# A change to a kernel

A Trainium2 kernel in raw Bass. Each change is traced through the code before it is run; then its result is given, and at the end why.

## The inputs

From the reference program:

~~~python
kernel_name = 'mk_prb_d2_jaxref_r8_587b2d'
~~~

The reference program's inputs, by name, type and shape:

~~~text
L0_attn_query: float32 [4, 1024, 128]
L0_attn_key: float32 [4, 256, 128]
L0_attn_value: float32 [4, 256, 128]
L0_attn_in_proj_weight: float32 [384, 128]
L0_attn_out_proj_weight: float32 [128, 128]
L0_ffn_w_gate: float32 [352, 128]
L0_ffn_w_up: float32 [352, 128]
L0_ffn_w_down: float32 [128, 352]
L1_attn_Wq: float32 [128, 128]
L1_attn_Wk: float32 [128, 128]
L1_attn_Wv: float32 [128, 128]
L1_attn_Wo: float32 [128, 128]
L1_attn_bo: float32 [128]
L1_attn_Wconv: float32 [128, 128, 3]
L1_ffn_gate_w: float32 [128, 8]
L1_ffn_bias: float32 [8]
L1_ffn_up_w: float32 [8, 128, 512]
L1_ffn_up_b: float32 [8, 512]
L1_ffn_down_w: float32 [8, 512, 128]
L1_ffn_down_b: float32 [8, 128]
L1_ffn_sw_up: float32 [128, 512]
L1_ffn_sb_up: float32 [512]
L1_ffn_sw_down: float32 [512, 128]
L1_ffn_sb_down: float32 [128]
~~~

## The kernel

This version passes the check below. Parts that the changes do not touch are left out, as marked.

~~~python
from contextlib import ExitStack
import concourse.bass as bass
from concourse import mybir
ALU = mybir.AluOpType
ACT = mybir.ActivationFunctionType
F32 = mybir.dt.float32
BF16 = mybir.dt.bfloat16
F32R = mybir.dt.float32r
I32 = mybir.dt.int32
U32 = mybir.dt.uint32
AX = mybir.AxisListType
P = 128
B, T, E = 4, 1024, 128
H, D = 16, 8
TILES = B * T // P
CHUNK = 512
CHUNKS = B * T // CHUNK
CT = CHUNK // P
INNER = 352
FPB = 16
STRIDE = 3
KEYS1 = 1 + (T - STRIDE) // STRIDE + 1
EXPERTS, HID = 8, 512
HT = HID // P
GH = 4
GROUPS = H // GH
PARTS = 3
# ... lines 28 to 30 left out
EPS = 1e-5
# ... lines 32 to 35 left out
START = 1
COLUMN_US, LOAD_US, PASS_US, LANE_US, REDUCE_US, EXP_US, EXP_COLUMN_US, TAIL_US, STORE_US, LOADED_US = (
# ... lines 38 to 40 left out
BANKS = 3
BANK_USES = ("fill", "turn_max", "turn_out")
COUNTS = {
    "project": """
        xn_ready xq_steps xn_turned xnt_copied q_projected k_projected v_projected xq_turned xqt_copied
        heads_done rests_done middles_done tails_done v_copied
        q_stored0 q_stored1 k_stored0 k_stored1""",
    "ffn": """
        operand_cleared gate_up_done silu_done hidden_steps magic_done hq_ready hq_turned hqt_copied down_done y_added""",
    "attention": """
# ... lines 51 to 60 stand in the diff
        cut_done cut_stored0 cut_stored1 x_head x_tail x_turned up_done gelu_done heads_act heads_dve tails_done
        down_done sums_read y_turned rows_done pairs_added totals_added bias_added o_turned ot_copied projected
        x_added res_steps res_ready""",
}
TOPK = 2
SLOT_TILES = (B * T * TOPK - EXPERTS) // CHUNK + EXPERTS
SLOTS = SLOT_TILES * CHUNK
ROW = E + 2
# ... lines 69 to 72 left out
BATCH_CUTS = CUTS // (B - 1)
# ... lines 74 to 77 left out
def prime(eng, semaphores):
    for semaphore in semaphores.values():
        eng.sem_inc(semaphore, START)
def wait_apart(eng, semaphore, value, passed):
    eng.wait_ge(semaphore, value)
    eng.sem_inc(passed, 1)
def fp4_scales(eng, x, amax, scale, inverse, step, base, scale_free=None):
    eng.tensor_reduce(amax, x, AX.X, ALU.max, apply_absolute_value=True).then_inc(step, 1)
    eng.wait_ge(step, base + 1)
    if scale_free is not None:
        eng.wait_ge(*scale_free)
    eng.tensor_scalar(scale, amax, 1.0 / 6.0, 1e-12, ALU.mult, ALU.max).then_inc(step, 1)
# ... lines 90 to 107 left out
def moments(dve, stats, mean, var, tmp, step, base):
    n_half = P // 2
    dve.tensor_tensor(mean, stats[:, :, 1], stats[:, :, 4], ALU.add).then_inc(step, 1)
    dve.tensor_tensor(tmp, stats[:, :, 1], stats[:, :, 4], ALU.subtract).then_inc(step, 1)
    dve.tensor_tensor(var, stats[:, :, 2], stats[:, :, 5], ALU.add).then_inc(step, 1)
    dve.wait_ge(step, base + 3)
    dve.tensor_scalar(mean, mean, 0.5, None, ALU.mult).then_inc(step, 1)
    dve.scalar_tensor_tensor(tmp, tmp, 0.25, tmp, ALU.mult, ALU.mult).then_inc(step, 1)
    dve.wait_ge(step, base + 5)
    dve.scalar_tensor_tensor(var, var, 1.0 / (2 * n_half), tmp, ALU.mult, ALU.add).then_inc(step, 1)
def split_parts(pool, x, rest, parts, step, base, passed):
    pool.tensor_scalar(parts[:, 0, :], x, 1.0, 0.0, ALU.mult, ALU.add).then_inc(step, 1)
    pool.wait_ge(step, base + 1)
    pool.tensor_tensor(rest, x, parts[:, 0, :], ALU.subtract).then_inc(step, 1)
    wait_apart(pool, step, base + 2, passed)
    pool.tensor_scalar(parts[:, 1, :], rest, 1.0, 0.0, ALU.mult, ALU.add).then_inc(step, 1)
    pool.wait_ge(step, base + 3)
    pool.tensor_tensor(parts[:, 2, :], rest, parts[:, 1, :], ALU.subtract).then_inc(step, 1)
ROW_PARTS = ((0, 3), (3, 2), (5, 1))
Q_ORDER, K_ORDER = range(PARTS), range(PARTS - 1, -1, -1)
LOADS = 4 * len(ROW_PARTS)
STORES = 16 * PARTS
def store_parts(sp, where, order, parts, first, count, stored):
    for row, part in enumerate(order):
        dst = where[:, row, :, :, bass.ds(first, count)].rearrange("g d a t -> g (d a) t")
        sp.dma_start(dst, parts[:, part, :]).then_inc(stored, 16)
def load_operands(sp, sb, dram, layer, keys, b, g):
    loaded = sb["loaded"][g]
    for odd in range(2):
        r0 = PROWS * odd
        for product, n in ROW_PARTS:
            rows = slice(r0 + product * D, r0 + (product + n) * D)
            src = dram[f"q{layer}"][2 * g + odd, 0:n, :, :, bass.ds(b * T, T)].rearrange("n d a t -> (n d) a t")
            sp.dma_start(sb["qp"][g][rows, odd:GH:2, 0:T], src).then_inc(loaded, 16)
            src = dram[f"k{layer}"][2 * g + odd, PARTS - n:PARTS, :, :, bass.ds(b * keys, keys)].rearrange("n d a t -> (n d) a t")
            sp.dma_start(sb["kp"][g][rows, :, 0:keys], src).then_inc(loaded, 16)
# ... lines 144 to 150 left out
    for i, (where, rows, stored) in enumerate((("q0", Q_ORDER, "q_stored"), ("k0", K_ORDER, "k_stored"))):
# ... lines 152 to 154 left out
def first_projection(nc, io, sb, dram):
    with ExitStack() as ctx:
        def tmp(name, shape, dt=F32):
            return ctx.enter_context(nc.sbuf_tensor(name, shape, dt))
        def sem(name):
            return ctx.enter_context(nc.semaphore(name))
        def bank(name):
            return ctx.enter_context(nc.psum_tensor(name, [P, 512], F32))
# ... lines 163 to 165 left out
        stats, var, mtmp = tmp("n_stats", [P, TILES, 6]), tmp("n_var", [P, TILES]), tmp("n_tmp", [P, TILES])
        NB = CHUNK // FPB
        xn = [tmp(f"n_xn{i}", [P, CHUNK]) for i in range(2)]
        xv, xm, xq = (tmp(n, [P, CHUNK]) for n in ("n_v", "n_m", "n_xq"))
        am, sc, inv = (tmp(n, [P, NB]) for n in ("n_am", "n_sc", "n_inv"))
        xnt = tmp("n_xnt", [P, CHUNK])
        parts = qk_parts(sb)
        p_xn, p_xq, p_v, p_w = bank("n_pxn"), bank("n_pxq"), bank("n_pv"), bank("n_pw")
        p_qk = [[bank(f"n_p{name}{par}") for name in "qk"] for par in range(2)]
        w_zero, w_in, x_in, qkv_in = sem("w_zero"), sem("w_in"), [sem(f"x_in{b}") for b in range(B)], sem("qkv_in")
        stats_done, moment_steps, root_steps = sem("stats_done"), sem("moment_steps"), sem("root_steps")
# ... lines 177 to 182 left out
        BT = T // P
        s = sb["counts"]["project"]
        blocks = lambda a: a[:, :].rearrange("p (a b) -> p a b", b=FPB)
        X = sb["x"]
        block = ctx.enter_context(nc.Block())
        @block.sync
        def _(sp):
            x_view = io["x"].rearrange("b (g p) e -> p (b g) e", p=P)
            for b in range(B):
                tiles = slice(b * T // P, (b + 1) * T // P)
# ... lines 193 to 206 left out
        def _(pool):
            def root(b):
                tiles = slice(b * BT, (b + 1) * BT)
                pool.wait_ge(moment_steps, 6 * (b + 1))
                pool.tensor_scalar(var[:, tiles], var[:, tiles], 1.0, EPS, ALU.mult, ALU.add).then_inc(root_steps, 1)
                pool.wait_ge(root_steps, 2 * b + 1)
                pool.tensor_tensor(sb["rstd"][:, tiles], var[:, tiles], sb["minus_half"][:, tiles], ALU.pow)\
                    .then_inc(root_steps, 1)
# ... lines 215 to 261 left out
        def _(dve):
            def statistics(b):
                tiles = slice(b * BT, (b + 1) * BT)
# ... lines 265 to 268 left out
                moments(dve, stats[:, tiles, :], sb["mean"][:, tiles], var[:, tiles], mtmp[:, tiles], moment_steps, 6 * b)
            def normalise(n):
                if n % (BT // CT) == 0:
                    dve.wait_ge(root_steps, 2 * (n * CT // BT + 1))
                    dve.wait_ge(moment_steps, 6 * (n * CT // BT + 1))
                if n >= 2:
                    dve.wait_ge(s["xn_turned"], n - 1)
                for t in range(CT):
                    g = n * CT + t
                    dve.tensor_scalar(xn[n % 2][:, t * P:(t + 1) * P], X[:, g, :], sb["mean"][:, g:g + 1],
                                      sb["rstd"][:, g:g + 1], ALU.subtract, ALU.mult).then_inc(s["xn_ready"], 1)
# ... lines 280 to 306 left out
            def turn_xn(n):
                pe.wait_ge(s["xn_ready"], (n + 1) * CT)
                if n:
                    pe.wait_ge(s["xnt_copied"], n)
                for t in range(CT):
                    last = pe.transpose(p_xn[:, t * P:(t + 1) * P], xn[n % 2][:, t * P:(t + 1) * P], sb["ident"][:, :])
                last.then_inc(s["xn_turned"], 1)
# ... lines 314 to 320 left out
            def project(n):
                pe.wait_ge(s["xnt_copied"], n + 1)
                if n >= 2:
                    pe.wait_ge(s["tails_done"], 2 * (n - 1))
                for i, done in enumerate(("q_projected", "k_projected")):
                    pe.matmul(p_qk[n % 2][i][:, :], sb["wqkv"][:, i * E:(i + 1) * E], xnt[:, :],
                              start=True, stop=True, skip_group_check=True).then_inc(s[done], 1)
# ... lines 328 to 373 left out
            def copy_xn(n):
                act.wait_ge(s["xn_turned"], n + 1)
                if n:
                    act.wait_ge(s["v_projected"], n)
                act.activation(xnt[:, :], p_xn[:, :], ACT.Copy).then_inc(s["xnt_copied"], 1)
# ... lines 379 to 427 left out
def quantised_ffn(nc, sb, dram):
    with ExitStack() as ctx:
        def tmp(name, shape, dt=F32):
            return ctx.enter_context(nc.sbuf_tensor(name, shape, dt))
        def bank(name):
            return ctx.enter_context(nc.psum_tensor(name, [P, 512], F32))
# ... lines 434 to 543 left out
            def add(i):
                act.wait_ge(s["down_done"], START + i + 1)
                act.activation(sb["x"][:, 2 * i:2 * i + 2, :].rearrange("p a e -> p (a e)"), p_down[i % 2][:, 0:2 * P],
                               ACT.Copy).then_inc(s["y_added"], 1)
# ... lines 548 to 591 left out
class Geometry:
    def __init__(self, layer):
        self.layer = layer
        self.keys = T if layer == 0 else KEYS1
        self.key_tiles = -(-self.keys // P)
        self.fills, self.steps = [], []
# ... lines 598 to 611 left out
        for c in range(T // CHUNK):
            last_key = (c + 1) * CHUNK - 1 if layer == 0 else ((c + 1) * CHUNK - 1) // STRIDE
            reach = P if layer == 0 else P * STRIDE
            for kt in range(last_key // P + 1):
# ... lines 616 to 619 left out
                self.steps.append(dict(c=c, kt=kt, rows=min(P, self.keys - kt * P), off=off, mask=mask,
                                       first=kt == 0, last=kt == last_key // P))
        self.F, self.S = len(self.fills), len(self.steps)
        self.masked = [n for n, st in enumerate(self.steps) if st["mask"]]
        self.split = 5 if layer == 0 else 4
    def order(self):
        S, F, units = self.S, self.F, B * GROUPS
# ... lines 627 to 636 left out
        order, pe, dve, act, pool, use = [], 0, 0, 0, 0, 0
# ... lines 638 to 640 left out
        turns, outs, emptied, sums_free, before = [], [], [], 0, None
        while sums < units * S or outs:
            n, k, half = pairs // (2 * S), pairs // 2 % S, pairs % 2
            at = n + steps_share[k]
            bank = max(pe, banks[use % BANKS] + PASS_US)
# ... lines 646 to 662 left out
            if what in BANK_USES:
                mine, use = use % BANKS, use + 1
# ... lines 665 to 712 left out
def counted_before(layer):
    geo = Geometry(0)
# ... lines 715 to 721 left out
def attention(nc, io, sb, dram, layer):
    geo = Geometry(layer)
    F, S, M = geo.F, geo.S, len(geo.masked)
    v_all = sb[f"v{layer}"]
    mask_s = [sb["mask_s0"][:, :]] if layer == 0 else [sb["mask_s1"][:, r, :] for r in range(STRIDE)]
    with ExitStack() as ctx:
        def tmp(name, shape, dt=F32):
            return ctx.enter_context(nc.sbuf_tensor(f"a{layer}_{name}", shape, dt))
        def sem(name):
            return ctx.enter_context(nc.semaphore(f"a{layer}_{name}"))
# ... lines 732 to 761 left out
        def cut(pool, b, i):
            at = BATCH_CUTS * b + i
            wait_apart(pool, sb["raw_in"][i % 2], 16 * (BATCH_CUTS // 2 * b + i // 2 + 1), sb["passed"])
            wait_apart(pool, e[f"cut_stored{i % 2}"], START + 16 * (BATCH_CUTS // 2 * b + i // 2), sb["passed"])
            pool.tensor_scalar(parts[i % 2][:, 0, :], raw[i % 2][:, :], 1.0, 0.0, ALU.mult, ALU.add)\
                .then_inc(e["cut_done"], 1)
            pool.wait_ge(e["cut_done"], START + 2 * at + 1)
            pool.tensor_tensor(parts[i % 2][:, 1, :], raw[i % 2][:, :], parts[i % 2][:, 0, :].bitcast(F32), ALU.subtract)\
                .then_inc(e["cut_done"], 1)
        @block.sync
        def _(sp):
# ... lines 773 to 779 stand in the diff
                if what == "end" and layer == 0 and n < (B - 1) * GROUPS:
                    b, ends = n // GROUPS, n % GROUPS * 2 + k
                    if 2 <= ends < 2 + BATCH_CUTS:
                        cut_store(sp, b, ends - 2)
                    for i in {0: (0, 1)}.get(ends, (ends,)):
                        if i < BATCH_CUTS and ends != 1:
                            raw_load(sp, b, i)
                if what == "turn_max":
# ... lines 788 to 793 stand in the diff
                use += what in BANK_USES
        @block.gpsimd
        def _(pool):
            def stage(n):
                kt, full = geo.key_tiles, geo.keys // P
                f0 = n % GROUPS * GH * D
                v0 = n // GROUPS * kt
                dst = sb["vh"][n % 2]
                last = pool.tensor_copy(dst[:, 0:full, :, 0:D],
# ... lines 803 to 811 left out
            def zero_unseen(n, k, half):
# ... lines 813 to 815 left out
                wait_apart(pool, s["exp_done"], since["exp_done"] + 2 * (n * S + k) + half + 1, sb["passed"])
# ... lines 817 to 845 left out
        def _(pe):
# ... lines 847 to 850 left out
            def fill(n, k, use):
# ... lines 852 to 854 left out
                bank, w, nh = fresh_bank(use), f["width"], len(f["heads"])
# ... lines 856 to 892 left out
            def weigh(n, k):
# ... lines 894 to 901 left out
                for j in range(GH):
                    last = pe.matmul(p_o[VW * j:VW * (j + 1), st["off"]:CHUNK], sb["vh"][n % 2][0:st["rows"], st["kt"], j, :],
                                     probs[local % RING][0:st["rows"], j, st["off"]:CHUNK],
                                     start=st["first"], stop=st["last"], tile_position=(0, VW * j),
                                     skip_group_check=True)
# ... lines 907 to 942 left out
        def _(dve):
# ... lines 944 to 953 left out
            def tail(n, use):
                base = geo.split * n
                top = tops[n % 2]
# ... lines 957 to 959 left out
                    dve.tensor_tensor(later, later, tops_lead[n % 2][:, :, :], ALU.max).then_inc(s["split_steps"], 1)
# ... lines 961 to 968 left out
                dve.tensor_copy(top_parts[:, 1, :, :], top_rest[:, :, :]).then_inc(s["split_steps"], 1)
                dve.wait_ge(s["split_steps"], since["split_steps"] + base + 3)
                dve.tensor_tensor(top_parts[:, 2, :, :], top_rest[:, :, :], top_parts[:, 1, :, :], ALU.subtract)\
                    .then_inc(s["split_steps"], 1)
# ... lines 973 to 988 left out
            for what, n, k, part in order:
                if what == "fill":
                    fill(n, k, use)
                if what == "tail":
                    tail(n, use)
                if what == "turn_max":
                    copy_max(n, use)
                if what == "turn_out":
                    scale_out(n, k, use)
# ... lines 998 to 1008 stand in the diff
    pool.tensor_copy(sb["rows"][:, :, E:E + 1].bitcast(I32), sb["home"][:, choice, :].unsqueeze(2)).then_inc(p["rows_set"], 1)
    pool.tensor_copy(sb["rows"][:, :, E + 1:E + 2], sb["gates"][:, :, choice].unsqueeze(2)).then_inc(p["rows_set"], 1)
    pool.wait_ge(p["rows_set"], START + 2 * choice + 2)
def between_layers(nc, sb, dram):
    BT = T // P
    KT = -(-KEYS1 // P)
    with ExitStack() as ctx:
        def tmp(name, shape, dt=F32):
# ... lines 1017 to 1028 stand in the diff
        den = tmp("den", [P, BT])
        counted, spread = tmp("counted", [P, EXPERTS], I32), tmp("spread", [P, EXPERTS])
        upto, ends, base = tmp("upto", [P, EXPERTS, EXPERTS]), tmp("ends", [P, EXPERTS]), tmp("base", [P, EXPERTS])
# ... lines 1032 to 1141 stand in the diff
                pe.wait_ge(s["router_steps"], START + RS * B)
                pe.wait_ge(s["x_added"], START + CHUNKS)
                pe.matmul(p_y[:, 0:groups], sb["earlier"][:, :], sb["hot_sum"][:, :, :].rearrange("p t e -> p (t e)"),
                          start=True, stop=False, skip_group_check=True)
                for t in range(TILES):
                    later = TILES - t
                    last = pe.matmul(p_y[:, (t + 1) * EXPERTS:groups], sb["ones"][:, :],
# ... lines 1149 to 1268 stand in the diff
                ranks = p_y[:, 0:TILES * EXPERTS].rearrange("p (t e) -> p t e", e=EXPERTS)
                totals = p_y[:, TILES * EXPERTS:(TILES + 1) * EXPERTS]
                every = [P, TOPK, TILES, EXPERTS]
                dve.wait_ge(plan["ranked"], START + 1)
                dve.tensor_scalar(counted[:, :], totals, float(CHUNK - 1), None, ALU.add).then_inc(step, 1)
                dve.wait_ge(step, START + 1)
                dve.tensor_scalar(counted[:, :], counted[:, :], (1 << 31) - CHUNK, None, ALU.bitwise_and).then_inc(step, 1)
# ... lines 1276 to 1278 left out
                dve.tensor_tensor(upto[:, :, :], sb["upto"][:, :, :],
                                  spread[:, :].unsqueeze(1).broadcast_to([P, EXPERTS, EXPERTS]), ALU.mult).then_inc(step, 1)
                dve.wait_ge(step, START + 4)
                dve.tensor_reduce(ends[:, :], upto[:, :, :], AX.X, ALU.add).then_inc(step, 1)
                dve.wait_ge(step, START + 5)
                dve.tensor_tensor(base[:, :], ends[:, :], spread[:, :], ALU.subtract).then_inc(step, 1)
# ... lines 1285 to 1288 left out
                dve.tensor_tensor(place[:, :, :], ranks, base[:, :].unsqueeze(1).broadcast_to([P, TILES, EXPERTS]), ALU.add)\
                    .then_inc(step, 1)
                dve.tensor_reduce(expert_f[:, :], passed_by[:, :, :], AX.X, ALU.add).then_inc(step, 1)
                dve.wait_ge(step, START + 9)
                for i in range(TOPK):
                    dve.tensor_tensor(chosen[:, i, :, :], sb["hot"][:, i, :, :], place[:, :, :], ALU.mult).then_inc(step, 1)
                dve.tensor_scalar(sb["expert_of"][:, :], expert_f[:, :], float(EXPERTS - 1), None, ALU.min).then_inc(step, 1)
                dve.wait_ge(step, START + 12)
                dve.tensor_reduce(slot_f[:, :, :], chosen[:, :, :, :], AX.X, ALU.add).then_inc(step, 1)
# ... lines 1298 to 1306 stand in the diff
    UPS = JOBS * HT
    BEHIND = 3
    with ExitStack() as ctx:
        def tmp(name, shape, dt=F32):
            return ctx.enter_context(nc.sbuf_tensor("e_" + name, shape, dt))
        def bank(name):
            return ctx.enter_context(nc.psum_tensor("e_" + name, [P, 512], F32))
# ... lines 1314 to 1325 left out
        o_t = tmp("o_t", [P, CHUNK])
        res = [tmp(f"res{i}", [P, CT, P]) for i in range(2)]
        top, inv = tmp("top", [P, CT]), tmp("inv", [P, CT])
        p_up = [bank(f"pup{i}") for i in range(UR)]
        p_dn = [bank(f"pdn{i}") for i in range(2)]
        p_x, p_t, p_a, p_y = bank("px"), bank("pt"), bank("pa"), bank("py")
# ... lines 1332 to 1337 left out
        X = sb["x"]
# ... lines 1339 to 1355 left out
        def run(step):
            for m in range(HT * (JOBS + 1) + 1):
                step(m, m // HT, m % HT)
        @block.sync
        def _(sp):
# ... lines 1361 to 1395 left out
            for n in range(CHUNKS):
                for i in range(TOPK):
                    first = i * B * T + n * CHUNK
# ... lines 1399 to 1407 left out
        def _(pool):
# ... lines 1409 to 1423 left out
            for n in range(CHUNKS):
                pool.wait_ge(chosen_in[n // 2], 2 * 16 * TOPK)
                tiles = slice(n * CT, (n + 1) * CT)
# ... lines 1427 to 1433 left out
        def _(pe):
# ... lines 1435 to 1438 left out
            def up(m, j, h):
# ... lines 1440 to 1448 left out
                cols = slice(h * P, (h + 1) * P)
# ... lines 1450 to 1475 left out
            def turn_o(n):
                pe.wait_ge(s["ot_copied"], START + n)
                for t in range(CT):
                    last = pe.transpose(p_t[:, t * P:(t + 1) * P], sb["o"][:, n * CT + t, :], sb["ident"][:, :])
                last.then_inc(s["o_turned"], 1)
            def project(n):
                pe.wait_ge(s["ot_copied"], START + n + 1)
                pe.wait_ge(s["x_added"], START + n)
                for t in range(CT):
                    last = pe.matmul(p_a[:, t * P:(t + 1) * P], o_t[:, t * P:(t + 1) * P], sb["wo1"][:, :],
                                     start=True, stop=True)
                last.then_inc(s["projected"], 1)
# ... lines 1488 to 1586 left out
                dve.tensor_tensor(xc, xc, p_a[:, :].rearrange("p (t e) -> p t e", e=E), ALU.add).then_inc(s["x_added"], 1)
# ... lines 1588 to 1623 left out
        sb = {}
# ... lines 1625 to 1660 left out
        sb["counts"] = {stage: {n: ctx.enter_context(nc.semaphore(f"{stage}_{n}")) for n in names.split()}
                        for stage, names in COUNTS.items()}
        sb["loaded"] = [ctx.enter_context(nc.semaphore(f"loaded{g}")) for g in range(GROUPS)]
        sb["passed"] = ctx.enter_context(nc.semaphore("passed"))
        sb["later_in"] = ctx.enter_context(nc.semaphore("later_in"))
        dram = {f"{name}{layer}": nc.dram_tensor(f"{name}{layer}_parts", [2 * GROUPS, rows, D, 2, B * n], BF16,
                                                 kind="Internal").ap()
                for name, rows, layer, n in (("q", PARTS, 0, T), ("k", PARTS, 0, T),
                                             ("q", PARTS, 1, T), ("k", PARTS, 1, KEYS1))}
# ... lines 1670 to 1674 left out
            sb["v1"] = attentions.enter_context(nc.sbuf_tensor("v1", [P, B * -(-KEYS1 // P), E], F32))
# ... lines 1676 to 1678 left out
            sb["q1_parts"] = [attentions.enter_context(nc.sbuf_tensor(f"q1_kept{i}", [P, PARTS, CHUNK], BF16))
                              for i in range(2)]
# ... lines 1681 to 1692 left out
    rows = lambda v: np.ascontiguousarray(np.broadcast_to(v, (P,) + v.shape))
# ... lines 1694 to 1718 left out
~~~

## The check

Each version is built for the chip and then run in the instruction-level simulator with its race detector on. The run must end, and the outputs must be finite and agree with the reference within bounds. A version can fail by a data race, a semaphore race, a deadlock, NaN or inf, wrong values, a read of memory that it has not written, or a refusal by the build. The simulator fills memory that was never written with NaN and refuses most reads of bytes that still belong to an earlier tile. The race detector takes semaphore waits and drains, with what follows from them, as order. Queue order serves between TensorE's matmuls and transposes, except in the row-tile case below; on another engine it does not order a compute instruction's write after an earlier compute instruction's read, whatever the distance. It also counts as data races, when nothing orders them, two engines on one PSUM bank and 32-partition quadrant, reads included; two matmuls from different row tiles of one tiling mode into one bank and quadrant; and two Pool instructions in which different Q7 cores both read or both write the same 16 partitions, the cores being counted from each operand's start partition. A wait on an engine's compute instruction covers its earlier compute instructions. Most reads of SBUF or PSUM bytes last written under another tensor's name are refused, padding included.

## Change 1, to the kernel above

~~~diff
--- before.py
+++ after.py
@@ -51,10 +51,10 @@
         banks_filled banks_read split_steps maxima_stored scores_t_ready
         exp_done unseen_zeroed pv_done v_staged o_copied inverse_done""",
     "between": """
-        o_staged o_turned ot_copied projected x_added stats_done moment_steps root_steps xn_ready
-        xn_turned xnt_copied rows_kept xnt_saved q_projected q_copied split_steps q_stored logits_done conv_done
-        conv_copied k_projected k_copied v_projected v_copied k_stored router_steps sigmoid_done
-        conv_split""",
+        o_turned ot_copied projected x_added stats_done moment_steps root_steps xn_ready xn_turned xnt_copied
+        q_projected heads_done rests_done middles_done tails_done q_stored0 q_stored1 logits_done conv_done conv_copied
+        k_projected k_heads_done k_rests_done k_middles_done k_tails_done k_stored v_projected v_copied
+        router_steps sigmoid_done""",
     "plan": """
         ranked plan_steps rows_set""",
     "experts": """
@@ -773,7 +773,9 @@
             if layer == 1:
                 store_q1(sp, sb, dram, B - 1, 1)
                 store_k1(sp, sb, dram, B - 1)
-                sp.wait_ge(sb["counts"]["between"]["q_stored"], START + STORES * CHUNKS)
+                load_operands(sp, sb, dram, layer, geo.keys, 0, 1)
+                for par in range(2):
+                    sp.wait_ge(sb["counts"]["between"][f"q_stored{par}"], START + STORES * CHUNKS // 2)
                 sp.wait_ge(sb["counts"]["between"]["k_stored"], START + STORES * B)
             use = 0
             for what, n, k, part in order:
@@ -788,6 +790,8 @@
                     sp.wait_ge(s["banks_read"], read(use))
                     sp.dma_start(sb["qp"][n % GROUPS][KROWS:KROWS + PARTS, :, :].rearrange("r j t -> r (j t)"),
                                  top_rows[:, :]).then_inc(s["maxima_stored"], 16)
+                    if layer == 1 and n + 2 < GROUPS:
+                        load_operands(sp, sb, dram, layer, geo.keys, 0, n + 2)
                 if what == "next_load":
                     sp.wait_ge(s["scores_t_ready"], since["scores_t_ready"] + 2 * S * (n + 1))
                     load_operands(sp, sb, dram, layer, geo.keys, n // GROUPS + 1, n % GROUPS)
@@ -998,11 +1002,11 @@
                 use += what in BANK_USES
 def store_q1(sp, sb, dram, b, c):
     s = sb["counts"]["between"]
-    sp.wait_ge(s["split_steps"], START + 4 * (2 * b + c + 1))
-    store_parts(sp, dram["q1"], Q_ORDER, sb["q1_parts"][c], b * T + c * CHUNK, CHUNK, s["q_stored"])
+    sp.wait_ge(s["tails_done"], START + 2 * b + c + 1)
+    store_parts(sp, dram["q1"], Q_ORDER, sb["q1_parts"][c], b * T + c * CHUNK, CHUNK, s[f"q_stored{c}"])
 def store_k1(sp, sb, dram, b):
     s = sb["counts"]["between"]
-    sp.wait_ge(s["conv_split"], START + 4 * (b + 1))
+    sp.wait_ge(s["k_tails_done"], START + b + 1)
     store_parts(sp, dram["k1"], K_ORDER, sb["k1_parts"], b * KEYS1, KEYS1, s["k_stored"])
 def set_rows(pool, sb, choice):
     p = sb["counts"]["plan"]
@@ -1017,12 +1021,10 @@
             return ctx.enter_context(nc.sbuf_tensor("b_" + name, shape, dt))
         def bank(name):
             return ctx.enter_context(nc.psum_tensor("b_" + name, [P, 512], F32))
-        o_st, o_t, xn = tmp("o_st", [P, CHUNK]), tmp("o_t", [P, CHUNK]), tmp("xn", [P, CHUNK])
-        xnt = tmp("xnt", [P, T])
-        kct, kf, qf, rest = tmp("kct", [P, KEYS1]), tmp("kf", [P, KEYS1]), tmp("qf", [P, CHUNK]), tmp("rest", [P, CHUNK])
+        o_t, kct = tmp("o_t", [P, CHUNK]), tmp("kct", [P, KEYS1])
         q_parts, k_parts = sb["q1_parts"], sb["k1_parts"]
-        stats, mean, var, rstd, mtmp = (tmp("stats", [P, CT, 6]), tmp("mean", [P, CT]), tmp("var", [P, CT]),
-                                        tmp("rstd", [P, CT]), tmp("mtmp", [P, CT]))
+        stats, var, mtmp = tmp("stats", [P, TILES, 6]), tmp("var", [P, TILES]), tmp("mtmp", [P, TILES])
+        mean, rstd = sb["mean"], sb["rstd"]
         logit, sig = tmp("logit", [P, BT, EXPERTS]), tmp("sig", [P, BT, EXPERTS])
         top, where = tmp("top", [P, BT, 8]), tmp("where", [P, BT, 8], U32)
         where_f = tmp("where_f", [P, BT, 2])
@@ -1032,110 +1034,109 @@
         place, chosen = tmp("place", [P, TILES, EXPERTS]), tmp("chosen", [P, TOPK, TILES, EXPERTS])
         slot_f = tmp("slot_f", [P, TOPK, TILES])
         passed_by, expert_f = tmp("passed_by", [P, SLOT_TILES, EXPERTS]), tmp("expert_f", [P, SLOT_TILES])
-        p_t, p_y, p_xn, p_q, p_r, p_c, p_k, p_v = (bank(n) for n in "pt py pxn pq pr pc pk pv".split())
+        p_t, p_y, p_xn, p_c, p_k, p_v = (bank(n) for n in "pt py pxn pc pk pv".split())
+        p_q = [bank(f"pq{i}") for i in range(2)]
+        routed = [p_v[:, KT * P + i * BT * EXPERTS:KT * P + (i + 1) * BT * EXPERTS] for i in range(2)]
         s = sb["counts"]["between"]
         plan = sb["counts"]["plan"]
         RS = 1 + 2 * BT + 8
-        X = sb["x"]
+        X, xnt = sb["x"], sb["big"]
+        TURN, PROJECT, ADD, NORMALISE = 4, 3, 2, 1
+        steps = range(-TURN, CHUNKS + 2)
+        is_chunk = lambda n: 0 <= n < CHUNKS
+        tiles = lambda n: slice(n * CT, (n + 1) * CT)
+        cols = lambda n: slice(n * CHUNK, (n + 1) * CHUNK)
+        ended = lambda i: i // 2 - 1 if i >= 2 and i % 2 == 0 else None
+        lagged = lambda i: (i - 1) // 2 - 1 if i >= 3 and i % 2 == 1 else None
         block = ctx.enter_context(nc.Block())
-        def run(eng, chunk, batch=None):
-            with eng.Fori(0, B - 1) as b:
-                for c in range(2):
-                    chunk(2 * b + c + 1, 2 * b + c, b, c, more=True)
-                if batch:
-                    batch(b)
-            chunk(CHUNKS - 1, CHUNKS - 2, B - 1, 0)
-            chunk(None, CHUNKS - 1, B - 1, 1)
-            if batch:
-                batch(B - 1)
         @block.gpsimd
         def _(pool):
-            def root(n):
-                wait_apart(pool, s["moment_steps"], START + 6 * (n + 1), sb["passed"])
-                pool.tensor_scalar(var[:, :], var[:, :], 1.0, EPS, ALU.mult, ALU.add).then_inc(s["root_steps"], 1)
+            for n in range(CHUNKS):
+                pool.wait_ge(s["moment_steps"], START + 6 * (n + 1))
+                pool.tensor_scalar(var[:, tiles(n)], var[:, tiles(n)], 1.0, EPS, ALU.mult, ALU.add).then_inc(s["root_steps"], 1)
                 pool.wait_ge(s["root_steps"], START + 2 * n + 1)
-                pool.tensor_tensor(rstd[:, :], var[:, :], sb["minus_half"][:, 0:CT], ALU.pow)\
+                pool.tensor_tensor(rstd[:, tiles(n)], var[:, tiles(n)], sb["minus_half"][:, 0:CT], ALU.pow)\
                     .then_inc(s["root_steps"], 1)
-            def chunk(following, n, b, c, more=False):
-                if following is not None:
-                    root(following)
-                pool.wait_ge(s["q_copied"], START + n + 1)
-                wait_apart(pool, s["q_stored"], START + STORES * (2 * b), sb["passed"])
-                split_parts(pool, qf[:, :], rest[:, :], q_parts[c][:, :, :], s["split_steps"], START + 4 * n,
-                            sb["passed"])
-                pool.wait_ge(s["split_steps"], START + 4 * n + 4)
-            def batch(b):
-                pool.wait_ge(s["k_copied"], START + b + 1)
-                wait_apart(pool, s["k_stored"], START + STORES * b, sb["passed"])
-                split_parts(pool, kf[:, :], rest[:, 0:KEYS1], k_parts[:, :, :], s["conv_split"], START + 4 * b,
-                            sb["passed"])
-                pool.wait_ge(s["conv_split"], START + 4 * b + 4)
-            root(0)
-            run(pool, chunk, batch)
         @block.sync
         def _(sp):
-            store_q1(sp, sb, dram, 0, 0)
-            store_q1(sp, sb, dram, 0, 1)
-            store_k1(sp, sb, dram, 0)
-            sp.wait_ge(s["q_stored"], START + STORES * 2)
-            sp.wait_ge(s["k_stored"], START + STORES)
-            for g in range(GROUPS):
-                load_operands(sp, sb, dram, 1, KEYS1, 0, g)
-            with sp.Fori(1, B - 1) as b:
-                store_q1(sp, sb, dram, b, 0)
-                store_q1(sp, sb, dram, b, 1)
-                store_k1(sp, sb, dram, b)
-            store_q1(sp, sb, dram, B - 1, 0)
+            for b in range(B):
+                for c in range(2):
+                    if 2 * b + c < CHUNKS - 1:
+                        store_q1(sp, sb, dram, b, c)
+                if b < B - 1:
+                    store_k1(sp, sb, dram, b)
+                if b == 1:
+                    for par in range(2):
+                        sp.wait_ge(s[f"q_stored{par}"], START + STORES)
+                    sp.wait_ge(s["k_stored"], START + STORES)
+                    load_operands(sp, sb, dram, 1, KEYS1, 0, 0)
         @block.tensor
         def _(pe):
             def turn_o(n):
-                pe.wait_ge(s["o_staged"], START + n + 1)
-                pe.wait_ge(s["ot_copied"], START + n)
+                if n:
+                    pe.wait_ge(s["ot_copied"], START + n)
                 for t in range(CT):
-                    last = pe.transpose(p_t[:, t * P:(t + 1) * P], o_st[:, t * P:(t + 1) * P], sb["ident"][:, :])
+                    last = pe.transpose(p_t[:, t * P:(t + 1) * P], sb["o"][:, n * CT + t, :], sb["ident"][:, :])
                 last.then_inc(s["o_turned"], 1)
             def project(n):
                 pe.wait_ge(s["ot_copied"], START + n + 1)
-                pe.wait_ge(s["x_added"], START + n)
+                if n:
+                    pe.wait_ge(s["x_added"], START + n)
                 for t in range(CT):
                     last = pe.matmul(p_y[:, t * P:(t + 1) * P], o_t[:, t * P:(t + 1) * P], sb["wout"][:, :],
                                      start=True, stop=True)
                 last.then_inc(s["projected"], 1)
-            def chunk(following, n, b, c, more=False):
-                if following is not None:
-                    turn_o(following)
+            def turn_xn(n):
                 pe.wait_ge(s["xn_ready"], START + CT * (n + 1))
+                if n:
+                    pe.wait_ge(s["xnt_copied"], START + n)
                 for t in range(CT):
-                    last = pe.transpose(p_xn[:, t * P:(t + 1) * P], xn[:, t * P:(t + 1) * P], sb["ident"][:, :])
+                    last = pe.transpose(p_xn[:, t * P:(t + 1) * P], sb["rows"][:, n * CT + t, 0:E], sb["ident"][:, :])
                 last.then_inc(s["xn_turned"], 1)
-                if following is not None:
-                    project(following)
+            def query(n):
                 pe.wait_ge(s["xnt_copied"], START + n + 1)
-                pe.wait_ge(s["q_copied"], START + n)
-                pe.matmul(p_q[:, :], sb["wq1"][:, :], xnt[:, c * CHUNK:(c + 1) * CHUNK], start=True, stop=True)\
-                    .then_inc(s["q_projected"], 1)
-                if c == 0:
-                    pe.wait_ge(s["router_steps"], START + RS * b)
+                if n >= 2:
+                    pe.wait_ge(s["tails_done"], START + n - 1)
+                pe.matmul(p_q[n % 2][:, :], sb["wq1"][:, :], xnt[:, cols(n)], start=True, stop=True,
+                          skip_group_check=True).then_inc(s["q_projected"], 1)
+            def route(n):
+                b = n // 2
+                if b >= 2 and n % 2 == 0:
+                    pe.wait_ge(s["router_steps"], START + RS * (b - 2) + 1)
                 for t in range(CT):
-                    g = c * CT + t
-                    last = pe.matmul(p_r[:, g * EXPERTS:(g + 1) * EXPERTS], xnt[:, g * P:(g + 1) * P],
-                                     sb["gw"][:, :], start=True, stop=True)
+                    g = n % 2 * CT + t
+                    last = pe.matmul(routed[b % 2][:, g * EXPERTS:(g + 1) * EXPERTS],
+                                     xnt[:, n * CHUNK + t * P:n * CHUNK + (t + 1) * P], sb["gw"][:, :],
+                                     start=True, stop=True, skip_group_check=True)
                 last.then_inc(s["logits_done"], 1)
-            def batch(b):
-                pe.wait_ge(s["conv_copied"], START + 2 * b)
+            def take_off_q(n, part, copied):
+                pe.wait_ge(s[copied], START + n + 1)
+                pe.matmul(p_q[n % 2][:, :], sb["minus_identb"][:, :], q_parts[n % 2][:, part, :], start=False, stop=True,
+                          skip_group_check=True).then_inc(s["rests_done"], 1)
+            def take_off_k(b, part, copied):
+                pe.wait_ge(s[copied], START + b + 1)
+                pe.matmul(p_k[:, 0:KEYS1], sb["minus_identb"][:, :], k_parts[:, part, :], start=False, stop=True,
+                          skip_group_check=True).then_inc(s["k_rests_done"], 1)
+            def convolve(b):
+                pe.wait_ge(s["xnt_copied"], START + 2 * b + 2)
+                if b:
+                    pe.wait_ge(s["conv_copied"], START + 2 * b)
                 for j in range(STRIDE):
+                    first = b * T + j
                     last = pe.matmul(p_c[:, 0:KEYS1 - 1], sb["wconv"][:, j, :],
-                                     xnt[:, j:j + STRIDE * (KEYS1 - 2) + 1:STRIDE], start=(j == 0), stop=(j == 2))
+                                     xnt[:, first:first + STRIDE * (KEYS1 - 2) + 1:STRIDE], start=(j == 0), stop=(j == 2))
                 last.then_inc(s["conv_done"], 1)
+            def keys_values(b):
                 pe.wait_ge(s["conv_copied"], START + 2 * b + 2)
-                pe.wait_ge(s["k_copied"], START + b)
-                pe.matmul(p_k[:, 0:KEYS1], sb["wk1"][:, :], kct[:, :], start=True, stop=True)\
+                if b:
+                    pe.wait_ge(s["k_tails_done"], START + b)
+                    pe.wait_ge(s["v_copied"], START + 2 * b)
+                pe.matmul(p_k[:, 0:KEYS1], sb["wk1"][:, :], kct[:, :], start=True, stop=True, skip_group_check=True)\
                     .then_inc(s["k_projected"], 1)
-                pe.wait_ge(s["v_copied"], START + 2 * b)
                 for t in range(KT):
                     rows = min(P, KEYS1 - t * P)
                     last = pe.matmul(p_v[0:rows, t * P:(t + 1) * P], kct[:, t * P:t * P + rows], sb["wv1"][:, :],
-                                     start=True, stop=True)
+                                     start=True, stop=True, skip_group_check=True)
                 last.then_inc(s["v_projected"], 1)
             def rank():
                 groups = (TILES + 1) * EXPERTS
@@ -1149,120 +1150,141 @@
                                      sb["hot_sum"][:, t, :].unsqueeze(1).broadcast_to([P, later, EXPERTS]),
                                      start=False, stop=t == TILES - 1, skip_group_check=True)
                 last.then_inc(plan["ranked"], 1)
-            turn_o(0)
-            project(0)
-            run(pe, chunk, batch)
+            for i in steps:
+                if is_chunk(i):
+                    turn_xn(i)
+                if is_chunk(i - 1):
+                    take_off_q(i - 1, 0, "heads_done")
+                if ended(i) is not None:
+                    convolve(ended(i))
+                if lagged(i) is not None:
+                    take_off_k(lagged(i), 0, "k_heads_done")
+                if is_chunk(i + PROJECT):
+                    project(i + PROJECT)
+                if is_chunk(i):
+                    query(i)
+                    route(i)
+                if is_chunk(i - 1):
+                    take_off_q(i - 1, 1, "middles_done")
+                if ended(i) is not None:
+                    keys_values(ended(i))
+                if lagged(i) is not None:
+                    take_off_k(lagged(i), 1, "k_middles_done")
+                if is_chunk(i + TURN):
+                    turn_o(i + TURN)
             rank()
         @block.scalar
         def _(act):
             def copy_o(n):
                 act.wait_ge(s["o_turned"], START + n + 1)
-                act.wait_ge(s["projected"], START + n)
+                if n:
+                    act.wait_ge(s["projected"], START + n)
                 act.activation(o_t[:, :], p_t[:, :], ACT.Copy).then_inc(s["ot_copied"], 1)
-            def chunk(following, n, b, c, more=False):
-                if following is not None:
-                    copy_o(following)
+            def copy_xn(n):
                 act.wait_ge(s["xn_turned"], START + n + 1)
-                if c == 0:
+                act.activation(xnt[:, cols(n)], p_xn[:, :], ACT.Copy).then_inc(s["xnt_copied"], 1)
+            def head_q(n):
+                act.wait_ge(s["q_projected"], START + n + 1)
+                if n >= 2:
+                    act.wait_ge(s[f"q_stored{n % 2}"], START + STORES * (n // 2))
+                act.activation(q_parts[n % 2][:, 0, :], p_q[n % 2][:, :], ACT.Copy).then_inc(s["heads_done"], 1)
+            def rest_q(n, part, copied):
+                act.wait_ge(s["rests_done"], START + 2 * n + part)
+                act.activation(q_parts[n % 2][:, part, :], p_q[n % 2][:, :], ACT.Copy).then_inc(s[copied], 1)
+            def copy_convolved(b):
+                act.wait_ge(s["conv_done"], START + b + 1)
+                if b:
                     act.wait_ge(s["v_projected"], START + b)
-                    act.wait_ge(s["xnt_saved"], START + n)
-                    act.wait_ge(s["conv_copied"], START + 2 * b)
-                act.activation(xnt[:, c * CHUNK:(c + 1) * CHUNK], p_xn[:, :], ACT.Copy).then_inc(s["xnt_copied"], 1)
-                act.activation(sb["rows"][:, bass.ds(n * CT, CT), 0:E], xn[:, :].rearrange("p (t e) -> p t e", e=E),
-                               ACT.Copy).then_inc(s["rows_kept"], 1)
-                act.wait_ge(s["q_projected"], START + n + 1)
-                act.wait_ge(s["split_steps"], START + 4 * n)
-                act.activation(qf[:, :], p_q[:, :], ACT.Copy).then_inc(s["q_copied"], 1)
-            def batch(b):
-                act.wait_ge(s["conv_done"], START + b + 1)
                 act.activation(kct[:, 1:KEYS1], p_c[:, 0:KEYS1 - 1], ACT.Copy).then_inc(s["conv_copied"], 1)
-                act.wait_ge(s["xnt_copied"], START + 2 * b + 2)
-                act.activation(kct[:, 0:1], xnt[:, 0:1], ACT.Copy).then_inc(s["conv_copied"], 1)
+                act.activation(kct[:, 0:1], xnt[:, b * T:b * T + 1], ACT.Copy).then_inc(s["conv_copied"], 1)
+            def head_k_copy_v(b):
                 act.wait_ge(s["k_projected"], START + b + 1)
-                act.wait_ge(s["conv_split"], START + 4 * b)
-                act.activation(kf[:, :], p_k[:, 0:KEYS1], ACT.Copy).then_inc(s["k_copied"], 1)
+                if b:
+                    act.wait_ge(s["k_stored"], START + STORES * b)
+                act.activation(k_parts[:, 0, :], p_k[:, 0:KEYS1], ACT.Copy).then_inc(s["k_heads_done"], 1)
                 act.wait_ge(s["v_projected"], START + b + 1)
                 full = KEYS1 // P
-                act.activation(sb["v1"][:, bass.ds(b * KT, full), :],
+                act.activation(sb["v1"][:, b * KT:b * KT + full, :],
                                p_v[:, 0:full * P].rearrange("p (t f) -> p t f", f=P), ACT.Copy)\
                     .then_inc(s["v_copied"], 1)
                 rows = KEYS1 - full * P
-                act.activation(sb["v1"][0:rows, bass.ds(b * KT + full, 1), :],
-                               p_v[0:rows, full * P:(full + 1) * P].rearrange("p (t f) -> p t f", f=P), ACT.Copy)\
+                act.activation(sb["v1"][0:rows, b * KT + full, :], p_v[0:rows, full * P:(full + 1) * P], ACT.Copy)\
                     .then_inc(s["v_copied"], 1)
+            def rest_k(b, part, copied):
+                act.wait_ge(s["k_rests_done"], START + 2 * b + part)
+                act.activation(k_parts[:, part, :], p_k[:, 0:KEYS1], ACT.Copy).then_inc(s[copied], 1)
+            def sigmoid(b):
                 act.wait_ge(s["router_steps"], START + RS * b + 1)
                 act.activation(sig[:, :, :], logit[:, :, :], ACT.Sigmoid).then_inc(s["sigmoid_done"], 1)
-            copy_o(0)
-            run(act, chunk, batch)
+            for i in steps:
+                if is_chunk(i):
+                    copy_xn(i)
+                if ended(i) is not None:
+                    sigmoid(ended(i))
+                if is_chunk(i - 1):
+                    rest_q(i - 1, 1, "middles_done")
+                if ended(i) is not None:
+                    copy_convolved(ended(i))
+                if lagged(i) is not None:
+                    rest_k(lagged(i), 1, "k_middles_done")
+                if is_chunk(i):
+                    head_q(i)
+                if is_chunk(i - 1):
+                    rest_q(i - 1, 2, "tails_done")
+                if ended(i) is not None:
+                    head_k_copy_v(ended(i))
+                if lagged(i) is not None:
+                    rest_k(lagged(i), 2, "k_tails_done")
+                if is_chunk(i + TURN):
+                    copy_o(i + TURN)
         @block.vector
         def _(dve):
-            def stage_o(n):
-                dve.wait_ge(s["o_turned"], START + n)
-                dve.tensor_copy(o_st[:, :].rearrange("p (t e) -> p t e", e=E),
-                                sb["o"][:, bass.ds(n * CT, CT), :]).then_inc(s["o_staged"], 1)
-            def save(n, c):
-                dve.wait_ge(s["xnt_copied"], START + n + 1)
-                dve.tensor_copy(sb["big"][:, bass.ds(n * CHUNK, CHUNK)],
-                                xnt[:, c * CHUNK:(c + 1) * CHUNK]).then_inc(s["xnt_saved"], 1)
-            def normalise(n, beside):
-                tiles = bass.ds(n * CT, CT)
+            def add(n):
                 dve.wait_ge(s["projected"], START + n + 1)
-                dve.tensor_tensor(X[:, tiles, :], X[:, tiles, :], p_y[:, :].rearrange("p (t e) -> p t e", e=E), ALU.add)\
+                dve.tensor_tensor(X[:, tiles(n), :], X[:, tiles(n), :], p_y[:, :].rearrange("p (t e) -> p t e", e=E), ALU.add)\
                     .then_inc(s["x_added"], 1)
-                wait_apart(dve, s["x_added"], START + n + 1, sb["passed"])
-                for t in range(CT):
-                    dve.bn_stats(stats[:, t, :], X[:, bass.ds(n * CT + t, 1), :].rearrange("p a e -> p (a e)"))\
-                        .then_inc(s["stats_done"], 1)
+                dve.wait_ge(s["x_added"], START + n + 1)
+                for t in range(n * CT, (n + 1) * CT):
+                    dve.bn_stats(stats[:, t, :], X[:, t, :]).then_inc(s["stats_done"], 1)
                 dve.wait_ge(s["stats_done"], START + CT * (n + 1))
-                dve.wait_ge(s["root_steps"], START + 2 * n)
-                moments(dve, stats, mean[:, :], var[:, :], mtmp[:, :], s["moment_steps"], START + 6 * n)
-                beside()
+                moments(dve, stats[:, tiles(n), :], mean[:, tiles(n)], var[:, tiles(n)], mtmp[:, tiles(n)],
+                        s["moment_steps"], START + 6 * n)
+            def normalise(n):
                 dve.wait_ge(s["root_steps"], START + 2 * n + 2)
                 dve.wait_ge(s["moment_steps"], START + 6 * n + 6)
-                dve.wait_ge(s["xn_turned"], START + n)
-                dve.wait_ge(s["rows_kept"], START + n)
-                for t in range(CT):
-                    dve.tensor_scalar(xn[:, t * P:(t + 1) * P], X[:, bass.ds(n * CT + t, 1), :],
-                                      mean[:, t:t + 1], rstd[:, t:t + 1], ALU.subtract, ALU.mult)\
-                        .then_inc(s["xn_ready"], 1)
-            def chunk(following, n, b, c, more=False):
-                def beside():
-                    if more:
-                        stage_o(following + 1)
-                    save(n, c)
-                if following is not None:
-                    normalise(following, beside)
-                else:
-                    beside()
-            def batch(b):
-                step, base = s["router_steps"], RS * b
+                for t in range(n * CT, (n + 1) * CT):
+                    dve.tensor_scalar(sb["rows"][:, t, 0:E], X[:, t, :], mean[:, t:t + 1], rstd[:, t:t + 1],
+                                      ALU.subtract, ALU.mult).then_inc(s["xn_ready"], 1)
+            def logits(b):
                 dve.wait_ge(s["logits_done"], START + 2 * b + 2)
-                dve.tensor_tensor(logit[:, :, :], p_r[:, 0:BT * EXPERTS].rearrange("p (t e) -> p t e", e=EXPERTS),
+                dve.tensor_tensor(logit[:, :, :], routed[b % 2].rearrange("p (t e) -> p t e", e=EXPERTS),
                                   sb["gbias"][:, :].unsqueeze(1).broadcast_to([P, BT, EXPERTS]), ALU.add)\
-                    .then_inc(step, 1)
-                wait_apart(dve, s["sigmoid_done"], START + b + 1, sb["passed"])
+                    .then_inc(s["router_steps"], 1)
+            def choose(b):
+                step, base = s["router_steps"], START + RS * b
+                dve.wait_ge(s["sigmoid_done"], START + b + 1)
                 for t in range(BT):
                     dve.max(top[:, t, :], sig[:, t, :]).then_inc(step, 1)
-                wait_apart(dve, step, START + base + 1 + BT, sb["passed"])
+                dve.wait_ge(step, base + 1 + BT)
                 for t in range(BT):
                     dve.max_index(where[:, t, :], top[:, t, :], sig[:, t, :]).then_inc(step, 1)
                 at = base + 1 + 2 * BT
-                dve.wait_ge(step, START + at)
+                dve.wait_ge(step, at)
                 dve.tensor_copy(where_f[:, :, :], where[:, :, 0:2]).then_inc(step, 1)
                 dve.tensor_tensor(den[:, :], top[:, :, 0], top[:, :, 1], ALU.add).then_inc(step, 1)
-                dve.wait_ge(step, START + at + 2)
+                dve.wait_ge(step, at + 2)
                 wide = [P, BT, EXPERTS]
                 iota = sb["iota8"][:, :].unsqueeze(1).broadcast_to(wide)
-                tiles = bass.ds(b * BT, BT)
-                hot, hot2 = (sb["hot"][:, i, tiles, :] for i in range(TOPK))
+                mine = slice(b * BT, (b + 1) * BT)
+                hot, hot2 = (sb["hot"][:, i, mine, :] for i in range(TOPK))
                 dve.tensor_tensor(hot, iota, where_f[:, :, 0:1].broadcast_to(wide), ALU.is_equal).then_inc(step, 1)
                 dve.tensor_tensor(hot2, iota, where_f[:, :, 1:2].broadcast_to(wide), ALU.is_equal).then_inc(step, 1)
                 dve.tensor_scalar(den[:, :], den[:, :], 1e-6, None, ALU.add).then_inc(step, 1)
-                wait_apart(dve, step, START + at + 5, sb["passed"])
+                dve.wait_ge(step, at + 5)
                 dve.reciprocal(den[:, :], den[:, :]).then_inc(step, 1)
-                dve.tensor_tensor(sb["hot_sum"][:, tiles, :], hot, hot2, ALU.add).then_inc(step, 1)
-                dve.wait_ge(step, START + at + 7)
-                dve.tensor_tensor(sb["gates"][:, tiles, :], top[:, :, 0:TOPK],
+                dve.tensor_tensor(sb["hot_sum"][:, mine, :], hot, hot2, ALU.add).then_inc(step, 1)
+                dve.wait_ge(step, at + 7)
+                dve.tensor_tensor(sb["gates"][:, mine, :], top[:, :, 0:TOPK],
                                   den[:, :].unsqueeze(2).broadcast_to([P, BT, TOPK]), ALU.mult).then_inc(step, 1)
             def place_tokens():
                 step = plan["plan_steps"]
@@ -1298,9 +1320,15 @@
                 dve.wait_ge(step, START + 13)
                 dve.tensor_copy(sb["slots"][:, :, :], slot_f[:, :, :]).then_inc(step, 1)
             dve.memset(sb["hot_sum"][:, TILES:TILES + 1, :], 0.0)
-            stage_o(0)
-            normalise(0, lambda: stage_o(1))
-            run(dve, chunk, batch)
+            for i in steps:
+                if ended(i) is not None:
+                    logits(ended(i))
+                if is_chunk(i + NORMALISE):
+                    normalise(i + NORMALISE)
+                if is_chunk(i + ADD):
+                    add(i + ADD)
+                if ended(i) is not None:
+                    choose(ended(i))
             place_tokens()
 def experts(nc, sb, dram, io, out):
     JOBS = CHUNKS + SLOT_TILES
~~~

### Trace

1. Hunks in order.
- COUNTS["between"]: semaphores go from 28 to 30. Per-part counters for q and k are added, `q_stored` is split by parity, and staging counters are dropped.
- Attention `sp` prologue: loads group 1 of batch 0, then waits on both `q_stored` semaphores.
- `turn_max`: loads groups 2 and 3 for n = 0, 1.
- `store_q1`/`store_k1`: wait on `tails_done`/`k_tails_done`.
- Buffers: `o_st`, `xn`, `kf`, `qf`, `rest` go. `xnt` becomes `sb["big"]`, and normalised rows go into `sb["rows"]`.
- Banks: `p_r` goes, `p_q` becomes two, and router logits move into `p_v` as `routed[0..1]`.
- Pool, SP, PE, ACT and DVE bodies: unrolled and skewed over `steps`.

2. Constants: KEYS1 = 1 + 340 + 1 = 342, KT = 3, BT = 8, CT = 4, CHUNKS = 8. `routed` occupies columns 384..447 and 448..511 of `p_v`, while v uses 0..383. Bank total: six named plus two `p_q` = 8, which is all of PSUM. `steps` is -4..9. `ended` is 0,1,2,3 at i = 2,4,6,8; `lagged` is the same at i = 3,5,7,9. RS = 25: 1 + 8 + 8 + 2 + 3 + 2 + 1, which matches the printed increments.

3. Start-up: can the skew deadlock? PE runs turn_o(0) at i=-4 and project(0) at -3. DVE add(0) at -2 needs projected 1. PE project(1) at -2 needs add(0). DVE normalise(0) at -1 needs Pool's two root steps, which need moments(0) at -2. PE at i=0: project(3) needs x_added START+3, which is add(2) at DVE i=0; that needs project(2) at PE i=-1. No cycle.

4. Middle trip i=2. PE take_off_q(1,0) needs head 1 (ACT i=1). ACT rest_q(1,1) waits `START + 2 * n + part` = START+3, met by that matmul. take_off_q(1,1) needs middle 1, and the tail then waits START+4. Counts agree and no cycle forms.

5. Stores. head_q(2) waits q_stored0 at START+48, fed by store (0,0) after tail 0. At SP b=1 the wait for START+48 comes after stores (1,0) and (1,1) were issued; could their DMAs fill the count? Store (1,0) follows tail 2, hence head_q(2), hence the earlier 48; likewise (1,1) through head_q(3), and `k_stored` through head_k(1). The value is already reached, so this closes.

6. Single-bank handovers. `p_q[n % 2]`: PE adds only after `heads_done`/`middles_done`, and ACT reads only after `q_projected` or `rests_done`; chunk n+2 overwrites after `tails_done`. `p_k` follows the same pattern with `k_tails_done`. `p_t`, `p_xn`, `p_c` and `p_y` have their reader's semaphore before the next write. The first query matmul has start=True and the subtractions start=False, so accumulation stands.

7. SBUF reuse on DVE. `top`, `where` and `den` of batch 1 overwrite batch 0's. choose(1) waits sigmoid_done START+2; ACT's sigmoid(1) waited router_steps START+26, beyond all 25 steps of batch 0. `stats`, `mean`, `var` and `rows` use distinct columns per chunk. `kct` is rewritten after `v_projected`. Closed.

8. `p_v` is now touched by three engines: PE (route, keys_values), ACT (v copies) and DVE (logits). The Trainium skill's PSUM page states that two engines on one bank and quadrant collide even at disjoint columns, so `routed[0]` versus `routed[1]` gives no protection. Each crossing needs an order.

9. ACT's v copy(0) at i=2 against PE route(3): route(3) follows query(3), which waits xnt_copied START+4, i.e. copy_xn(3) at ACT i=3, later in ACT's queue than the copy. The wait covers it. The same holds for v copy(1) with route(5) and v copy(2) with route(7). ACT's v copies against DVE's logits(b): sigmoid(b) comes first on ACT and waits for logits(b), and logits(b+1) follows the route just named. Closed.

10. DVE logits(0) (DVE i=2) against PE route(2) (PE i=2): route has no wait of its own, since b = 1. Earlier in PE's i=2, project(5) waits `x_added` START+5, which is add(4). DVE's i=2 order is logits(0), normalise(3), add(4), so the wait covers logits(0). Closed by project.

11. i=4: logits(1) against route(4). project(7) waits x_added START+7, add(6), which is after logits(1) on DVE i=4. Closed the same way. Route's own wait, `START + RS * (b - 2) + 1` = START+1, reaches only logits(0).

12. i=6: logits(2) against route(6). project(9) does not exist, so that cover is gone. PE's waits before route(6):
- turn_xn(6): xn_ready START+28, normalise(6), DVE i=5, before logits(2); xnt_copied START+6.
- take_off_q(5,0): heads_done START+6, ACT i=5.
- convolve(2): xnt_copied START+6, conv_copied START+4 (ACT i=4).
- query(6): xnt_copied START+7, copy_xn(6), the first ACT item of i=6, ahead of sigmoid(2); tails_done START+5, ACT i=5.
- route(6): b=3, router_steps START + 25 + 1, which is logits(1).

None follows logits(2).

13. The opposite direction: logits(2) waits logits_done START+6, which is route(5), not route(6). So DVE's read of `routed[0]` (columns 384..447) and PE's writes to `routed[1]` (columns 448..511) of the same bank, on all partitions, are unordered. The wait in `route` guards reuse of the same half, not the other half's read of the shared bank.

14. Remaining crossings: keys_values(2) waits conv_copied START+6, after sigmoid(2), hence after logits(2). route(7) waits copy_xn(7), also after sigmoid(2). logits(3) has no later route, and keys_values(3) again follows sigmoid(3). The pair at i=6 is the only gap found.

15. Group loads: batch 0 was stored before group 0 was loaded on the same SP path, and groups 1 to 3 come later. Space shrinks through the removed buffers, though `stats`, `var` and `mtmp` grow by a few hundred bytes.

16. Weighing: no deadlock, missing write or count error was found. The gap at i=6 exists on every schedule, because the order is absent rather than late, and the check counts two engines on one bank and quadrant without order as a data race. Forecast: a data race on the `p_v` bank between logits(2) and route(6).

Verdict before the run: it fails with a data race (chance of passing: 8 in 100).

### Result

The version failed with a data race.

~~~text
PsumBankConflict: PSUM bank conflict (core 0): PE WRITE(b_pv) and the earlier DVE READ(b_pv) both use PSUM bank 5, partitions 0-31, and nothing orders them: the earlier instruction is DVE instruction #1275 and engine PE is only synchronized with DVE instructions through #1263.
Prior Instruction I-11177 : DVE TensorTensor wait:S[between_logits_done]>=7 out=[dt.float32@b_logit_set:[[64, 128], [1, 64]]] in=[dt.float32@b_pv_set+384:[[512, 128], [1, 64]], dt.float32@gbias_set:[[8, 128], [0, 8], [1, 8]]] op=AluOpType.add  update:S[between_router_steps]++1
Current Instruction I-10693 :  PE Matmult wait:S[between_router_steps]>=27 out=[dt.float32@b_pv_set+448:[[512, 128], [1, 8]]] in=[dt.float32@gw_set:[[8, 128], [1, 8]], dt.float32@big_set+3072:[[4096, 128], [1, 128]]] start_tensor_calc=True stop_tensor_calc=True tile_size=(128, 128) tile_position=(0, 0) 
~~~

## Trying a fix

Steps 12 and 13 found it: PE's write at `b_pv_set+448` is `route(6)`, whose wait >=27 reaches only `logits(1)`; DVE #1275, wait >=7, is `logits(2)` reading +384. `route` must wait for `logits(b - 1)`, since both halves share one bank.

~~~diff
--- before.py
+++ after.py
@@ -1102,6 +1102,6 @@
             def route(n):
                 b = n // 2
-                if b >= 2 and n % 2 == 0:
-                    pe.wait_ge(s["router_steps"], START + RS * (b - 2) + 1)
+                if b and n % 2 == 0:
+                    pe.wait_ge(s["router_steps"], START + RS * (b - 1) + 1)
                 for t in range(CT):
                     g = n % 2 * CT + t
~~~

`route(6)` now waits for START+51, the increment of `logits(2)`; `route(2)` and `route(4)` get explicit waits too. Each `logits(b - 1)` needs only routes already issued, and DVE's earlier items need nothing later on PE, so no cycle forms. The later increments of `choose` follow `sigmoid`, which waits for the same count. No space changes. The remaining risk is a second fault in left-out lines or the group loads that this one hid. Chance of passing: 86 in 100.

The patched version passed the check.

The pass confirms the cause, and the check finds no second fault; the version was not run on a chip. The patch cures the fault: `route(6)` now follows `logits(2)`, giving up that overlap. "`route(2)` and `route(4)` get explicit waits too" is false of `route(4)`, which already had one, for START+1, now START+26. Both were already ordered through `project`. The second half of `routed` now allows no overlap.

## Why change 1 failed

The deciding rule is in the check and in the Trainium skill's PSUM page: a TensorE write and a VectorE read in one bank and quadrant collide even at disjoint columns, with an error and wrong data. Before the change the router logits had a bank of their own, `p_r`, and each even chunk's writes waited for all `router_steps` of the batch before. A chip is exposed whenever the two accesses overlap (not run).

The trace in hindsight. The trace reached the reported pair itself. Step 12 decided it by listing the PE waits of trip i = 6 up to `route(6)`; the latest DVE work they cover is `normalise(6)`, which ends 12 DVE instructions before the read, as #1263 and #1275 say. Step 13 closed the reverse direction. Step 1 is false in one detail that the verdict does not use: the PE, ACT and DVE bodies run over `steps`, while Pool loops over chunks and SP over batches, unskewed. The failing run stopped at `route(6)` and left the closures of steps 6, 7 and 9 unsettled for the trips after it. The patched version ran to the end with no deadlock, race or wrong value, which bears them out under the check. Step 15 formed no space total; the build accepting the kernel settles space.

To carry over. When regions are packed into one PSUM bank, look for an order between every two accesses by different engines to the same 32-partition quadrant, whatever the columns and reads included, and repeat the check in the last trips of a skewed loop, where a stage whose wait gave the order has dropped out.
